# A change to a kernel

A Trainium2 kernel in raw Bass for eight cores. Each change is traced through the code before it is run; then its result is given, and at the end why.

## The inputs

The reference program's inputs, by name, type and shape, before any split over the cores:

~~~text
L0_attn_x: float32 [8, 512, 128]
L0_attn_Wq: float32 [128, 1024]
L0_attn_Wk: float32 [128, 1024]
L0_attn_Wv: float32 [128, 1024]
L0_attn_Wo: float32 [1024, 128]
L0_attn_rel_emb: float32 [32, 16]
L0_ffn_gate_w: float32 [2, 128]
L0_ffn_w1: float32 [2, 128, 512]
L0_ffn_b1: float32 [2, 512]
L0_ffn_w2: float32 [2, 512, 128]
L0_ffn_b2: float32 [2, 128]
L0_ffn_sw1: float32 [128, 512]
L0_ffn_sb1: float32 [512]
L0_ffn_sw2: float32 [512, 128]
L0_ffn_sb2: float32 [128]
L0_c: float32 [8, 128]
L0_wmod: float32 [128, 768]
~~~

## The kernel

This version passes the check below. Parts that the changes do not touch are left out, as marked.

~~~python
from contextlib import ExitStack
import numpy as np
import concourse.bass as bass
from concourse import mybir
F32 = mybir.dt.float32
F16 = mybir.dt.float16
BF16 = mybir.dt.bfloat16
ALU = mybir.AluOpType
ACT = mybir.ActivationFunctionType
AXX = mybir.AxisListType.X
CORES = 8
P = 128
S, D = 512, 128
H, DK = 16, 64
TPB = S // P
PAIRS = H // 2
RING = 3
HID, EXPERTS = 512, 3
HC = HID // P
CHUNKS = EXPERTS * HC
EPS = 1e-5
BUCKETS, EXACT = 32, 8
FAR = 91
BAND = 2 * FAR + P - 2
OFFS = 2 * (FAR + P - 2) + 1
M_ROW = DK
M_SCALE = 32.0
K_HI, Q_HI, K_LO, Q_LO = range(4)
FAR_ROW = M_ROW + 1
FAR_ROWS = 4 * TPB
B_ROWS = FAR_ROW + FAR_ROWS
HALF = H // 2
T_ID, T_HI, T_LO, T_HEAD = 0, P, P + 1, P + 2
T_C = T_HEAD + HALF
T_B1 = T_C + 1
T_B2 = T_B1 + 12
T_GATE = T_B2 + 3
T_REL = T_GATE + 2
T_COLS = T_REL + BUCKETS
PAIR_COLS = 4 * P
WQ, WK, WV, WO = 0, P, 2 * P, 3 * P
W1 = PAIRS * PAIR_COLS
# ... lines 43 to 48 stand in the diff
ACT_PARTS = ((0, 0), (0, 1))
# ... lines 50 to 55 stand in the diff
    return [kt for kt in range(TPB) if kt not in pool_lo_tiles(n, hh)]
def lo_count(tiles, n, hh):
    return sum(len(tiles(i, j)) for i in range(n + 1) for j in range(2) if (i, j) <= (n, hh))
def band_of(kt):
    first = P * kt - FAR + 1
    q0, q1 = max(0, first), min(S, first + BAND)
    return q0, q1, q0 - first
HALF_ORDER = ((0, 1, 2, 3), (1, 2, 3, 0))
HALF_TILES = [(half, hh, kt) for half in range(2) for hh in range(2) for kt in HALF_ORDER[half]]
def half_band(half, kt):
    q0, q1, c0 = band_of(kt)
    a, b = max(q0, half * S // 2), min(q1, (half + 1) * S // 2)
    return (a, b, c0 + a - q0) if a < b else None
def half_bands(j):
    return sum(half_band(half, kt) is not None for half, _, kt in HALF_TILES[:j + 1])
def bucket_of(n):
    a = abs(n)
    b = a if a < EXACT else EXACT + sum(a * a >= 64 * 2 ** j for j in range(1, EXACT))
    return b + (BUCKETS // 2 if n < 0 else 0)
def shape_constants():
    onehot = np.zeros((BUCKETS, OFFS), np.float32)
    for m in range(OFFS):
        onehot[bucket_of(OFFS // 2 - m), m] = 1
    select = np.zeros((BUCKETS, P), np.float32)
    masks = np.zeros((P, 2 + HALF), np.float32)
    indicator = np.zeros((P, S), np.float16)
    keyrows = np.zeros((1 + FAR_ROWS, S), np.float16)
# ... lines 83 to 97 left out
def adaln_program(nc, ins, consts, out):
    x_d = ins["x"].rearrange("(t p) d -> p t d", p=P)
# ... lines 100 to 103 left out
    with ctx:
        ctx.enter_context(nc.allow_non_contiguous_dma(reason="small transposed vectors"))
        def sb(name, shape, dt=F32):
            return ctx.enter_context(nc.sbuf_tensor(name, shape, dt))
        def sem(name):
            return ctx.enter_context(nc.semaphore(name))
        twin = [ctx.enter_context(nc.psum_tensor(f"twin{i}", [P, 2 * S], F32)) for i in range(4)]
        bank = [twin[i // 2][:, i % 2 * S:i % 2 * S + S] for i in range(8)]
# ... lines 112 to 116 left out
        w_raw = sb("w_raw", [P, WCOLS])
        wqk_hi = sb("wqk_hi", [P, PAIRS * 2 * P], F16)
        w2_hi = sb("w2_hi", [P, WCOLS - W2], F16)
        w_lo = sb("w_lo", [P, WCOLS], F16)
# ... lines 121 to 156 left out
        mod = sb("mod", [P, 6])
        gate_diag = sb("gate_diag", [P, 3 * P])
        out_rows = sb("out_rows", [P, 2 * P])
        wo_gated = sb("wo_gated", [P, 2 * P])
        gates = sb("gates", [P, 6])
        b2_sum = sb("b2_sum", [P, 2])
        b2g = sb("b2g", [P, 1])
        gate_step = sb("gate_step", [P, 1])
        ones = sb("ones", [P, P])
        idle = sb("idle", [P, S], BF16)
        gate32 = sb("gate32", [P, P])
        gate_hi = sb("gate_hi", [P, P], F16)
        gate_lo = sb("gate_lo", [P, P], F16)
        stats = sb("stats", [P, TPB * 6])
        mean_var = sb("mean_var", [P, TPB * 2])
        var_eps = sb("var_eps", [P, TPB])
        minus_half = sb("minus_half", [P, TPB])
        rstd = sb("rstd", [P, TPB])
        hid, hid_lo, xm = probs[:, 0:4 * S], probs_lo[:, 0:4 * S], probs_lo[:, 4 * S:8 * S]
        last_probs, last_lo = op_b[:, 0:16 * S].bitcast(F32), op_b[:, 16 * S:24 * S]
        (tables_in, buckets_in, x_in, wmod_in, wmod_rest_in, indicator_in, keyrows_in, max_keys_in, bias_out, far_out,
         far_in, stored) = map(sem, ("tables_in", "buckets_in", "x_in", "wmod_in", "wmod_rest_in", "indicator_in",
                                     "keyrows_in", "max_keys_in", "bias_out", "far_out", "far_in", "stored"))
        spread_a = [sem("spread_a0"), sem("spread_a1")]
        spread_b = [sem("spread_b0"), sem("spread_b1")]
        first_spread = sem("first_spread")
# ... lines 183 to 189 stand in the diff
            sem, ("exp_loaded", "silu", "mod_mm", "mod_out", "mod_ready"))
        rel_step, rel_turned, rel_mm, far_mm, bias_row = map(sem, ("rel_step", "rel_turned", "rel_mm", "far_mm", "bias_row"))
        far_step = sem("far_step")
        gates_ready, ffn_ready, gate_diff, gate_cast = sem("gates_ready"), sem("ffn_ready"), sem("gate_diff"), sem("gate_cast")
        wqk_hi_done, w_lo_pool = sem("wqk_hi_done"), sem("w_lo_pool")
        minus_filled, rest_done, qkv_lo_act = sem("minus_filled"), sem("rest_done"), sem("qkv_lo_act")
        proj_copied, qkv_lo_pool = sem("proj_copied"), sem("qkv_lo_pool")
        exp_band = sem("exp_band")
        ffn_hi_done, ffn_lo_done, hid_lo_pool = sem("ffn_hi_done"), sem("ffn_lo_done"), sem("hid_lo_pool")
        rows_copied, last_ctx_out, x_biased = sem("rows_copied"), sem("last_ctx_out"), sem("x_biased")
        ones_in_v, halves, idle_filled = sem("ones_in_v"), sem("halves"), sem("idle_filled")
        ln = [{k: sem(f"ln{ph}_{k}") for k in ("stats", "aggr", "eps", "rstd", "xn", "xT", "h32", "hi", "lo")}
              for ph in range(2)]
        (proj_done, scores_done, tops_done, top_done, topT_done, mrow_done, qkv_hi, qkv_lo, exp_done, band_done,
         lo_dve, lo_pool, pv_done, recip_done, norm_done, ctxT_done, ctx_out, wo_done) = map(
            sem, ("proj_done", "scores_done", "tops_done", "top_done", "topT_done", "mrow_done", "qkv_hi",
                  "qkv_lo", "exp_done", "band_done", "lo_dve", "lo_pool", "pv_done", "recip_done",
                  "norm_done", "ctxT_done", "ctx_out", "wo_done"))
        y_scaled = sem("y_scaled")
        diag_done, spread_gate, wo_ready = sem("diag_done"), sem("spread_gate"), sem("wo_ready")
        attn_out, resid, x_kept = sem("attn_out"), sem("resid"), sem("x_kept")
        gate_done, masked, up_done, hid_done, hid_lo_done, down_done, y_done = map(
            sem, ("gate_done", "masked", "up_done", "hid_done", "hid_lo_done", "down_done", "y_done"))
        block = ctx.enter_context(nc.Block())
        def st_bank(kt):
            return bank[kt % 2]
        PV, PROJ, TURN, WOUT = bank[4], bank[5], bank[6], bank[7]
        FIRST_BANKS = (bank[2], bank[3], TURN, bank[1])
# ... lines 218 to 222 left out
        def pv_bank(n, hh):
            return PROJ if n >= PAIRS - 2 and hh == 0 else PV
        LAST_PV = (PROJ, PV)
        RESID_BANKS = (bank[3], bank[2])
        GATE_BANK, MOE_BANKS = WOUT, (PV, TURN)
        UP_BANKS = (bank[0], bank[1], PROJ)
        LN_BANKS = ((bank[0], bank[1]), (PROJ, TURN))
        ROW_BANKS = (PROJ, TURN, TURN, TURN)
        LEFT, RIGHT = HALVES = slice(0, S // 2), slice(S // 2, S)
        LAST = PAIRS - 1
        def last_tile(hh, kt, a, b):
            return slice((hh * TPB + kt) * S + a, (hh * TPB + kt) * S + b)
# ... lines 235 to 242 left out
        PROJ_BANK = {(0, 1): PV, (1, 1): PV, (2, 1): PV}
        MOD_BANK, REL_BANK = bank[2], bank[3]
        def proj_bank(n, k):
            return PROJ_BANK.get((n, k), PROJ)
        def part(n, i):
            o = ((n % RING) * 4 + i) * S
            return slice(o, o + S)
# ... lines 250 to 272 left out
        def w_cols(n, part):
            o = n * PAIR_COLS + part
            return slice(o, o + P)
        def w_top(o, count=P):
            return w_raw[:, o:o + count].bitcast(BF16)[:, 1:2 * count:2]
# ... lines 278 to 284 left out
        def biases_in(queue, n):
            toeplitz = bass.AP(tensor=bias_scratch.tensor, offset=bias_scratch.offset + 2 * n * OFFS,
                               ap=[[1, P], [OFFS, 2], [1, BAND]])
            cols = slice(1 + 2 * n * BAND, 1 + 2 * (n + 1) * BAND)
            queue.dma_start(exp_bias[:, cols].rearrange("p (h c) -> p h c", h=2), toeplitz).then_inc(bias_in[n], 16)
        def row_tile(ph, t):
            return (x if ph == 0 else RESID_BANKS[2 * t // TPB])[:, t * P:t * P + P]
        @block.sync
        def _(sp):
            def load_pair(n, first=0, end=PAIR_COLS):
                cols = slice(n * PAIR_COLS + first, n * PAIR_COLS + end)
                sp.dma_start(w_raw[:, cols], ins["w"][:, cols]).then_inc(*pair_loaded(n, end - P))
            def key_rows(first, end, signal):
                sp.dma_start(op_b[M_ROW + first:M_ROW + end, :].rearrange("p (s c) -> p s c", c=2 * S)[:, :, S:2 * S],
                             consts["keyrows"][first:end, :].unsqueeze(1).to_broadcast([end - first, H, S])
                             ).then_inc(signal, 16)
            sp.dma_start(x[:, :].rearrange("p (t d) -> p t d", d=D), x_d).then_inc(x_in, 16)
            load_pair(0, 0, WV)
            sp.dma_start(buckets[:, :], consts["buckets"]).then_inc(buckets_in, 16)
            sp.dma_start(indicator[:, :], consts["indicator"]).then_inc(indicator_in, 16)
# ... lines 305 to 310 left out
            sp.dma_start(wmod[:, 2 * D:], ins["wmod"][:, 2 * D:]).then_inc(wmod_rest_in, 16)
            def max_row_in(rows, n, h):
                o = cols_b(n, h)
                return sp.dma_start(op_b[M_ROW:M_ROW + 1, o:o + S].rearrange("o (t c) -> o t c", c=P),
                                    rows[h * TPB:h * TPB + TPB, :])
            def max_rows_in(n):
                sp.wait_ge(mrow_done, n + 1)
                for h in range(n == 0, 2):
                    max_row_in(max_row, n, h).then_inc(mrow_in, 16)
            def spread_a_hi(n, h, signal):
                o, first = cols_a(n, h), part(n, K_HI).start
                sp.dma_start(op_a[0:DK, o:o + 2 * S], parts[h * DK:h * DK + DK, first:first + 2 * S]).then_inc(signal, 16)
            def spread_a_lo(n, h, signal):
                o, first = cols_a(n, h), part(n, K_HI).start
                source = parts[h * DK:h * DK + DK, first:first + 4 * S].rearrange("p (i c) -> p i c", c=S)
                sp.dma_start(op_a[DK:P, o:o + 2 * S].rearrange("p (i c) -> p i c", c=S),
                             source[:, K_HI:Q_LO + 1:Q_LO - K_HI, :]).then_inc(signal, 16)
            def spread_b_parts(n, h, signal):
                o, first = cols_b(n, h), part(n, Q_HI).start
                sp.dma_start(op_b[0:DK, o:o + 2 * S], parts[h * DK:h * DK + DK, first:first + 2 * S]).then_inc(signal, 16)
            def spread(n):
                sp.wait_ge(qkv_hi, nth(n, 1))
                for h in range(2):
                    spread_a_hi(n, h, spread_a[n % 2])
                sp.wait_ge(*lo_part_done(n, 0))
                for h in range(2):
                    spread_a_lo(n, h, spread_a[n % 2])
                sp.wait_ge(*lo_part_done(n, 1))
                for h in range(2):
                    spread_b_parts(n, h, spread_b[n % 2])
            sp.wait_ge(qkv_hi, nth(0, 1))
            spread_a_hi(0, 0, first_spread)
            sp.wait_ge(far_step, 8)
            sp.dma_start(far_scratch.rearrange("(g p) c -> p g c", g=2),
                         far_stage[:, :].rearrange("p (g c) -> p g c", g=2)).then_inc(far_out, 16)
            sp.wait_ge(bias_row, 1)
            sp.dma_start(bias_scratch, eb_row[:, :]).then_inc(bias_out, 16)
            spread_a_hi(0, 1, spread_a[0])
            sp.wait_ge(*lo_part_done(0, 0))
            spread_a_lo(0, 0, first_spread)
            sp.wait_ge(far_out, 16)
            sp.dma_start(op_b[FAR_ROW:B_ROWS, :].rearrange("p (s c) -> p s c", c=2 * S)[:, :, 0:S],
                         far_scratch.rearrange("(s p) c -> p s c", p=FAR_ROWS)).then_inc(far_in, 16)
            sp.wait_ge(*lo_part_done(0, 1))
            spread_b_parts(0, 0, first_spread)
            sp.wait_ge(first_mrow_done, 1)
            max_row_in(first_max_row, 0, 0).then_inc(first_mrow_in, 16)
            sp.wait_ge(bias_out, 16)
            biases_in(sp, 0)
            spread_a_lo(0, 1, spread_a[0])
            spread_b_parts(0, 1, spread_b[0])
            max_rows_in(0)
            spread(1)
            load_pair(4)
            for it in range(PAIRS):
                if it < LAST:
                    biases_in(sp, it + 1)
                if it + 5 < PAIRS:
                    load_pair(it + 5)
                if it < LAST:
# ... lines 371 to 380 stand in the diff
                sp.dma_start(out_d[:, tiles, :], x[:, HALVES[half]].rearrange("p (t d) -> p t d", d=D)).then_inc(stored, 16)
            sp.wait_ge(stored, 32)
        @block.gpsimd
        def _(pool):
            def inverse_std(ph, half):
                tiles = slice(2 * half, 2 * half + 2)
                pool.wait_ge(halves, 1)
                pool.wait_ge(ln[ph]["eps"], half + 1)
                pool.tensor_tensor(rstd[:, tiles], var_eps[:, tiles], minus_half[:, tiles],
                                   ALU.pow).then_inc(ln[ph]["rstd"], 1)
            def pair_weights_lo(n, first=0, end=PAIR_COLS):
                if first == 0:
                    pool.wait_ge(wqk_hi_done, n + 1)
                    o = n * PAIR_COLS
                    mm = pool.tensor_tensor(w_lo[:, o:o + WV], w_raw[:, o:o + WV], qk_hi(n, 0, 2), ALU.subtract)
                if end > WV:
                    pool.wait_ge(*pair_loaded(n, WV))
                    o = n * PAIR_COLS + WV
                    mm = pool.tensor_tensor(w_lo[:, o:o + P], w_raw[:, o:o + P], w_top(o), ALU.subtract)
                mm.then_inc(w_lo_pool, 1)
            def far_constants():
                both, lo, rows = far[:, 0:2], far[:, 2:4], far[:, 4:6]
                pool.wait_ge(far_step, 2)
                pool.tensor_copy(far_hi[:, :], both).then_inc(far_step, 1)
                pool.wait_ge(far_step, 3)
                pool.tensor_tensor(lo, both, far_hi[:, :], ALU.subtract).then_inc(far_step, 1)
                pool.tensor_scalar(rows, far_hi[:, :], part_hi, None, ALU.mult)
# ... lines 408 to 418 left out
                                       v_hi[:, o:o + 2 * TPB * VP].rearrange("p (a c) -> p a c", c=VP)[:, :, 0:DK],
                                       ALU.subtract).then_inc(qkv_lo_pool, 1)
                else:
                    pool.tensor_tensor(parts[:, part(n, LO_PART[k])], copy[:, :], parts[:, part(n, HI_PART[k])],
                                       ALU.subtract).then_inc(qkv_lo_pool, 1)
            pool.memset(v_hi[:, :].rearrange("p (a c) -> p a c", c=VP)[:, :, DK:VP], 1.0).then_inc(ones_in_v, 1)
            pool.memset(ones[:, :], 1.0)
            inverse_std(0, 0)
            inverse_std(0, 1)
            pair_weights_lo(0, 0, WV)
            pool.wait_ge(tables_in, 16)
            far_constants()
            pair_weights_lo(0, WV)
            pair_weights_lo(1)
            pair_weights_lo(2)
            lo_part(1, 1)
            def lower_parts(n, hh):
                for kt in pool_lo_tiles(n, hh):
                    o = (hh * TPB + kt) * S
                    pool.wait_ge(exp_done, 8 * n + 4 * hh + kt + 1)
                    pool.wait_ge(band_done, 8 * n + 4 * hh + kt + 1)
                    pool.tensor_tensor(probs_lo[:, o:o + S], probs[:, o:o + S],
                                       probs[:, o:o + S].bitcast(BF16)[:, 1:2 * S:2],
                                       ALU.subtract).then_inc(lo_pool, 1)
            def ffn_weights_lo(k):
                block = FFN_ORDER[k]
# ... lines 445 to 451 stand in the diff
                    top = w2_hi[:, o - W2:o - W2 + PAIR_COLS]
                pool.tensor_tensor(w_lo[:, cols], w_raw[:, cols], top, ALU.subtract).then_inc(ffn_lo_done, 1)
            def gate_difference():
                pool.tensor_tensor(gate_step[:, :], gateT[:, 1:2], gateT[:, 0:1], ALU.subtract).then_inc(gate_diff, 1)
                pool.tensor_tensor(b2_sum[:, 0:1], b2T[:, 0:1], b2T[:, 1:2], ALU.add)
                pool.drain()
                pool.tensor_tensor(b2_sum[:, 1:2], b2_sum[:, 0:1], b2T[:, 2:3], ALU.add)
            def expert_constants():
                pool.wait_ge(gate_cast, 2)
                pool.tensor_tensor(gate_lo[:, :], gate32[:, :], gate_hi[:, :], ALU.subtract)
                pool.wait_ge(gates_ready, 1)
                pool.tensor_scalar(b2g[:, :], gates[:, 1:2], b2_sum[:, 1:2], None, ALU.mult).then_inc(ffn_ready, 1)
            for it in range(LAST):
                if it == 4:
                    gate_difference()
                if it == LAST - 1:
                    expert_constants()
                lower_parts(it, 0)
                if it + 3 < PAIRS:
                    pair_weights_lo(it + 3)
                if it == LAST - 2:
                    ffn_weights_lo(0)
                if it == LAST - 1:
                    ffn_weights_lo(1)
                    ffn_weights_lo(2)
                lower_parts(it, 1)
            ffn_weights_lo(3)
            def last_lower_part(half, hh, i):
                kt = HALF_ORDER[half][i]
                j = HALF_TILES.index((half, hh, kt))
                cols = last_tile(hh, kt, half * S // 2, (half + 1) * S // 2)
                pool.wait_ge(exp_done, 8 * LAST + j + 1)
                pool.wait_ge(band_done, 8 * LAST + half_bands(j))
                pool.tensor_tensor(last_lo[:, cols], last_probs[:, cols],
                                   last_probs[:, cols].bitcast(BF16)[:, 1:S:2], ALU.subtract).then_inc(lo_pool, 1)
            def hidden_lo(j):
                o = (j % 4) * S
                if j >= 4:
                    pool.wait_ge(down_done, j - 3)
                pool.wait_ge(hid_done, j + 1)
                pool.tensor_tensor(hid_lo[:, o:o + S // 2], hid[:, o:o + S // 2],
                                   hid[:, o:o + S // 2].bitcast(BF16)[:, 1:S:2], ALU.subtract).then_inc(hid_lo_pool, 1)
            def residual_with_bias(half):
                pool.wait_ge(x_kept, half + 1)
                pool.wait_ge(rows_copied, 1)
                rows = x[:, HALVES[half]].rearrange("p (t d) -> p t d", d=D)
                pool.tensor_tensor(rows, rows, out_rows[:, P:2 * P].unsqueeze(1).to_broadcast([P, TPB // 2, D]),
                                   ALU.add).then_inc(x_biased, 1)
# ... lines 500 to 513 stand in the diff
            hidden_lo(11)
            residual_with_bias(1)
            hidden_lo(15)
            hidden_lo(19)
            hidden_lo(23)
        @block.scalar
        def _(act):
            act.dma_start(tables[:, :], ins["tables"]).then_inc(tables_in, 16)
            act.dma_start(wmod[:, 0:2 * D], ins["wmod"][:, 0:2 * D]).then_inc(wmod_in, 16)
            act.wait_ge(halves, 1)
            act.activation(cT[:, 2:3], minus_half[:, 0:1], ACT.Exp).then_inc(exp_loaded, 1)
            act.wait_ge(tables_in, 16)
            act.activation(cT[:, 1:2], tables[:, T_C:T_C + 1], ACT.Exp, scale=-1.0).then_inc(silu, 1)
            act.activation(minus_ident[:, :], ident, ACT.Copy, scale=-1.0).then_inc(minus_filled, 1)
            def qk_weights_hi(n):
                act.wait_ge(*pair_loaded(n, WQ))
                o = n * PAIR_COLS
# ... lines 531 to 537 stand in the diff
                s, psum = ln[ph], LN_BANKS[ph][half]
                act.wait_ge(s["xT"], half + 1)
                if ph == 0 and half == 1:
                    act.wait_ge(s["h32"], 1)
                if ph == 1:
                    act.wait_ge(s["xT"], 4)
                act.activation(hT_hi[:, HALVES[half]], psum[:, HALVES[half]], ACT.Identity,
                               bias=mod[:, shift:shift + 1], scale=mod[:, scale:scale + 1]).then_inc(s["hi"], 1)
            def modulate_tile_hi(t, shift, scale):
                s, rows = ln[1], slice(t * P, t * P + P)
                act.wait_ge(s["xT"], t + 1)
                if t == 1:
                    act.wait_ge(s["h32"], 1)
                act.activation(hT_hi[:, rows], ROW_BANKS[t][:, rows], ACT.Identity,
                               bias=mod[:, shift:shift + 1], scale=mod[:, scale:scale + 1]).then_inc(s["hi"], 1)
            qk_weights_hi(0)
            act.wait_ge(mod_ready, 1)
            modulate_hi(0, 0, 0, 1)
            modulate_hi(0, 1, 0, 1)
            def exponentials(n, hh, kts):
                for kt in kts:
                    if kt == 0 and n > 0:
                        act.wait_ge(pv_done, 2 * n - 1 + hh)
                        act.wait_ge(lo_dve, lo_count(dve_lo_tiles, n - 1, hh))
                        act.wait_ge(lo_pool, lo_count(pool_lo_tiles, n - 1, hh))
                    o = (hh * TPB + kt) * S
                    act.wait_ge(scores_done, 8 * n + 4 * hh + kt + 1)
                    q0, q1, _ = band_of(kt)
                    for a, b in ((0, q0), (q1, S)):
                        if a < b:
                            outside = act.activation(probs[:, o + a:o + b], st_bank(kt)[:, a:b], ACT.Exp)
                    outside.then_inc(exp_done, 1)
                    act.activation(st_bank(kt)[:, q0:q1], st_bank(kt)[:, q0:q1], ACT.Exp).then_inc(exp_band, 1)
# ... lines 571 to 593 left out
            def context_out(n):
                act.wait_ge(ctxT_done, n + 1)
                act.activation(ctxT[:, :], TURN[:, :], ACT.Copy).then_inc(ctx_out, 1)
# ... lines 597 to 604 left out
            act.activation(first_max_row[:, :], bank[0][0:TPB, 0:P], ACT.Copy,
                           scale=-1.0 / M_SCALE).then_inc(first_mrow_done, 1)
            pair_hi_part(1, 0)
            pair_hi_part(1, 1)
            max_rows_out(0)
            qk_weights_hi(2)
            copy_projection(1, 1)
            exponentials(0, 0, (0, 1))
            pair_hi_part(2, 0)
            exponentials(0, 0, (2,))
            pair_hi_part(2, 1)
            exponentials(0, 0, (3,))
            qk_weights_hi(3)
            act.wait_ge(ones_in_v, 1)
            v_hi_part(0)
            exponentials(0, 1, (0,))
            max_rows_out(1)
            exponentials(0, 1, (1,))
            v_hi_part(1)
            exponentials(0, 1, (2, 3))
            v_hi_part(2)
            for it in range(1, LAST):
                project = it + 2 < PAIRS
                exponentials(it, 0, (0, 1))
                if project:
                    pair_hi_part(it + 2, 0)
                if it + 3 < PAIRS:
                    qk_weights_hi(it + 3)
                if it == LAST - 1:
                    act.wait_ge(ffn_ready, 1)
# ... lines 635 to 650 stand in the diff
                    act.activation(gate32[:, :], ones[:, :], ACT.Copy, scale=gate_step[:, 0:1]).then_inc(gate_cast, 1)
                if 4 <= it < 7:
                    ffn_weights_hi(it - 4)
            def last_exponentials(half, hh, tiles):
                for kt in tiles:
                    j = HALF_TILES.index((half, hh, kt))
                    q0, q1 = half * S // 2, (half + 1) * S // 2
                    band = half_band(half, kt)
                    a, b = band[:2] if band else (q0, q0)
                    act.wait_ge(scores_done, 8 * LAST + j + 1)
                    for c, d in ((q0, a), (b, q1)):
                        if c < d:
                            outside = act.activation(last_probs[:, last_tile(hh, kt, c, d)], st_bank(j)[:, c:d], ACT.Exp)
                    outside.then_inc(exp_done, 1)
                    if band:
                        act.activation(st_bank(j)[:, a:b], st_bank(j)[:, a:b], ACT.Exp).then_inc(exp_band, 1)
            def last_context_out(half):
                act.wait_ge(ctxT_done, PAIRS + half)
                act.activation(last_ctxT[:, HALVES[half]], TURN[:, HALVES[half]], ACT.Copy).then_inc(last_ctx_out, 1)
            def keep_residual(half):
                act.wait_ge(ln[1]["xn"], 2 * half + 2)
                act.activation(x[:, HALVES[half]], RESID_BANKS[half][:, HALVES[half]], ACT.Copy).then_inc(x_kept, 1)
            act.wait_ge(pv_done, 2 * LAST - 1)
            last_exponentials(0, 0, HALF_ORDER[0])
            act.wait_ge(wo_ready, 1)
            act.activation(out_rows[:, :], TURN[:, P:3 * P], ACT.Copy).then_inc(rows_copied, 1)
            act.wait_ge(wo_done, PAIRS - 2)
# ... lines 678 to 680 left out
            context_out(LAST - 1)
# ... lines 682 to 705 left out
        @block.vector
        def _(dve):
# ... lines 708 to 721 left out
            def modulated_rows(ph, half, shift, scale):
# ... lines 723 to 726 left out
                psum, cols = LN_BANKS[ph][half], HALVES[half]
                dve.tensor_scalar(h32[:, cols], psum[:, cols], mod[:, scale:scale + 1], mod[:, shift:shift + 1],
                                  ALU.mult, ALU.add).then_inc(ln[ph]["h32"], 1)
            def modulated_tile(t, shift, scale):
                rows = slice(t * P, t * P + P)
# ... lines 732 to 807 left out
            def tops(n, t):
                if t == 0:
                    dve.wait_ge(topT_done, n)
                dve.wait_ge(tops_done, 8 * n + 2 * t + 2)
                dve.reduce_max(row_max[:, t:t + TPB + 1:TPB], s_twin(n, t)[:, :].rearrange("p (h c) -> p h c", c=S),
                               AXX).then_inc(top_done, 2)
# ... lines 814 to 827 left out
            def pair_lo_part(n, k):
                dve.wait_ge(qkv_hi, nth(n, k))
                dve.tensor_tensor(parts[:, part(n, LO_PART[k])], proj_bank(n, k)[:, :], parts[:, part(n, HI_PART[k])],
                                  ALU.subtract).then_inc(qkv_lo, 1)
# ... lines 832 to 838 left out
            def gate_out_weights():
# ... lines 840 to 842 left out
                weights = w_raw[:, (LAST - 1) * PAIR_COLS:(LAST + 1) * PAIR_COLS].rearrange("p (n c) -> p n c", n=2)
# ... lines 844 to 852 left out
            def normalise(n, hh, tiles=slice(0, TPB)):
# ... lines 854 to 863 left out
            pair_lo_part(1, 0)
            dve.wait_ge(mod_mm, 2)
            dve.tensor_copy(mod[:, 2:6], bank[1][:, 2:6]).then_inc(mod_out, 1)
            def scaled_context(n, hh):
                reciprocals(n, hh)
                normalise(n, hh)
            tops(1, 0)
            tops(1, 1)
            band(0, 0, 0)
            tops(1, 2)
            band(0, 0, 1)
            pair_lo_part(2, 0)
            band(0, 0, 2)
            tops(1, 3)
            band(0, 0, 3)
            pair_lo_part(2, 1)
            v_lo_part(0)
            band(0, 1, 0)
            tops(2, 0)
            band(0, 1, 1)
            v_lo_part(1)
            band(0, 1, 2)
            band(0, 1, 3)
            tops(2, 1)
            v_lo_part(2)
            for it in range(1, LAST - 1):
                scaled_context(it - 1, 0)
                if it == 3:
                    gates_from_mod()
                band(it, 0, 0)
                band(it, 0, 1)
# ... lines 895 to 905 stand in the diff
                v_lo_part(it + 2)
                band(it, 1, 3)
                tops(it + 2, 1)
            n = LAST - 1
            scaled_context(n - 1, 0)
            band(n, 0, 0)
# ... lines 912 to 919 stand in the diff
            lo(n, 1, TPB - 1)
            def last_band(half, hh, kt):
                j = HALF_TILES.index((half, hh, kt))
                if j == 0:
                    dve.wait_ge(bias_in[LAST], 16)
                q0, q1, c0 = half_band(half, kt)
                g2 = (2 * LAST + hh + 1) * BAND
                dve.wait_ge(exp_band, 8 * LAST + half_bands(j))
                dve.tensor_tensor(last_probs[:, last_tile(hh, kt, q0, q1)], st_bank(j)[:, q0:q1],
                                  exp_bias[:, g2 - c0:g2 - c0 - (q1 - q0):-1], ALU.mult).then_inc(band_done, 1)
            def last_lower_part(half, hh):
                kt = HALF_ORDER[half][TPB - 1]
                j = HALF_TILES.index((half, hh, kt))
                cols = last_tile(hh, kt, half * S // 2, (half + 1) * S // 2)
                dve.wait_ge(exp_done, 8 * LAST + j + 1)
                dve.tensor_tensor(last_lo[:, cols], last_probs[:, cols],
                                  last_probs[:, cols].bitcast(BF16)[:, 1:S:2], ALU.subtract).then_inc(lo_dve, 1)
            def last_scaled_context(half):
                pv = LAST_PV[half][:, 0:TPB * (DK + 1)].rearrange("p (t c) -> p t c", c=DK + 1)
                dve.wait_ge(pv_done, 2 * LAST + half + 1)
                dve.wait_ge(norm_done, 2 * LAST + half)
                dve.reciprocal(recip[:, :].unsqueeze(2), pv[:, :, DK:DK + 1]).then_inc(recip_done, 1)
                dve.wait_ge(recip_done, 2 * LAST + half + 1)
                dve.wait_ge(ctxT_done, LAST)
                rows = slice(half * TPB // 2, (half + 1) * TPB // 2)
                for hh in range(2):
                    own = slice(hh * TPB // 2, (hh + 1) * TPB // 2)
# ... lines 947 to 957 left out
            def mask(half, e, k):
                dve.wait_ge(gate_done, half + 1)
                o, cols = (2 * e + k) * S, HALVES[half]
                src = (hT_hi, hT_lo)[k]
                dve.scalar_tensor_tensor(xm[:, o + cols.start:o + cols.stop], GATE_BANK[:, cols], 0.0, src[:, cols],
# ... lines 963 to 1023 left out
        @block.tensor
        def _(pe):
            def keep_warm(o, count):
                for _ in range(count):
                    pe.matmul(o[:, :], idle[:, 0:P], idle[:, :], start=True, stop=True)
            pe.wait_ge(idle_filled, 1)
            keep_warm(PV, WARM_HEAD[0])
# ... lines 1031 to 1040 left out
            def modulation(i):
                o = MOD_BANK if i < 2 else bank[1]
# ... lines 1043 to 1045 left out
            keep_warm(PV, WARM_HEAD[1])
# ... lines 1047 to 1050 left out
            keep_warm(PV, WARM_HEAD[2])
# ... lines 1052 to 1055 left out
            keep_warm(PV, WARM_HEAD[3])
# ... lines 1057 to 1068 left out
            def v_passes(n, start):
                c = w_cols(n, WV)
                pe.wait_ge(*pair_split(n, WV))
                for t in range(TPB):
                    rows = slice(t * P, t * P + P)
# ... lines 1074 to 1078 left out
            def project(n, k):
                wait_bank(n, k)
                (v_passes(n, True) if k == 2 else q_or_k_passes(n, k, True)).then_inc(proj_done, 1)
# ... lines 1082 to 1099 left out
            def first_rough_scores(hh, t):
# ... lines 1101 to 1106 left out
                head, q = slice(hh * DK, hh * DK + DK), part(0, Q_HI).start + t * P
                pe.matmul(FIRST_BANKS[t][:, :], parts[head, q:q + P], parts[head, part(0, K_HI)],
                          start=True, stop=True).then_inc(tops_done, 1)
            def rough_scores(n, t):
# ... lines 1111 to 1119 left out
                for hh in range(2):
                    head = slice(hh * DK, hh * DK + DK)
                    pe.matmul(s_bank(n, t, hh)[:, :], parts[head, q:q + P], parts[head, part(n, K_HI)],
                              start=True, stop=True).then_inc(tops_done, 1)
            def scores(n, hh, kt):
                idx = 8 * n + 4 * hh + kt
                if idx >= 2:
                    pe.wait_ge(exp_done, idx - 1)
                    pe.wait_ge(band_done, idx - 1)
                if (n, hh, kt) == (0, 0, 0):
                    pe.wait_ge(first_spread, 3 * 16)
                elif kt == 0 and hh == (n == 0):
                    pe.wait_ge(*spread_a_done(n))
                if (n, hh, kt) == (0, 0, 1):
                    pe.wait_ge(mod_out, 1)
                a, b = cols_a(n, hh), cols_b(n, hh)
                keys, queries = op_a[:, a + kt * P:a + kt * P + P], op_a[:, a + S:a + 2 * S]
                pe.matmul(st_bank(kt)[:, :], keys, queries, start=True, stop=False)
                if kt == 0 and hh == 0:
                    if n == 0:
                        pe.wait_ge(first_mrow_in, 16)
                    else:
                        pe.wait_ge(*spread_b_done(n))
                        pe.wait_ge(mrow_in, 32 * n + 16)
                if (n, hh, kt) == (0, 1, 0):
                    pe.wait_ge(*spread_b_done(0))
                    pe.wait_ge(mrow_in, 16)
                keys, queries = op_b[0:B_ROWS, b + S + kt * P:b + S + kt * P + P], op_b[0:B_ROWS, b:b + S]
                pe.matmul(st_bank(kt)[:, :], keys, queries, start=False, stop=True).then_inc(scores_done, 1)
# ... lines 1149 to 1184 left out
            def last_scores(half, hh, kt):
                j = HALF_TILES.index((half, hh, kt))
                cols = HALVES[half]
# ... lines 1188 to 1196 left out
                pe.matmul(st_bank(j)[:, cols], op_a[:, a + kt * P:a + kt * P + P],
                          op_a[:, a + S + cols.start:a + S + cols.stop], start=True, stop=False)
# ... lines 1199 to 1201 left out
                pe.matmul(st_bank(j)[:, cols], op_b[0:B_ROWS, b + S + kt * P:b + S + kt * P + P],
                          op_b[0:B_ROWS, b + cols.start:b + cols.stop], start=False, stop=True).then_inc(scores_done, 1)
            def attend_last(half):
# ... lines 1205 to 1208 left out
                for hh in range(2):
                    for i, kt in enumerate(HALF_ORDER[half]):
# ... lines 1211 to 1213 left out
                        for t in range(TPB // 2):
                            o = (hh * TPB // 2 + t) * (DK + 1)
                            first = half * S // 2 + t * P
                            cols = last_tile(hh, kt, first, first + P)
                            p_hi = last_probs[:, cols].bitcast(BF16)[:, 1:2 * P:2]
# ... lines 1219 to 1221 left out
                            mm = pe.matmul(out_all, last_lo[:, cols], vh, start=False,
# ... lines 1223 to 1235 left out
            def out_product(n):
                o = n * PAIR_COLS + WO
                pe.wait_ge(ctx_out, n + 1)
                pe.matmul(WOUT[:, :], w_raw[:, o:o + P], ctxT[:, :], start=n == 0, stop=n == LAST - 2).then_inc(wo_done, 1)
            def token_product(n, half):
                source = ctxT if n < LAST else last_ctxT
                for t in range(half * TPB // 2, (half + 1) * TPB // 2):
                    cols = slice(t * P, t * P + P)
                    mm = pe.matmul(RESID_BANKS[half][:, cols], source[:, cols],
# ... lines 1245 to 1268 left out
            keep_warm(TURN, WARM_HEAD[4])
# ... lines 1270 to 1277 left out
            pe.transpose(bank[0][0:TPB, 0:P], row_max[:, 0:TPB], ident).then_inc(first_topT_done, 1)
# ... lines 1279 to 1281 left out
            project(1, 0)
            project(1, 1)
# ... lines 1284 to 1290 left out
            rough_scores(1, 0)
            pe.wait_ge(bias_row, 1)
            rough_scores(1, 1)
            keep_warm(bank[0], WARM_HEAD[5])
            pe.wait_ge(keyrows_in, 16)
            pe.wait_ge(max_keys_in, 16)
            pe.wait_ge(far_in, 16)
            scores(0, 0, 0)
            scores(0, 0, 1)
            rough_scores(1, 2)
            project(2, 0)
            scores(0, 0, 2)
            rough_scores(1, 3)
            project(2, 1)
            scores(0, 0, 3)
            project(0, 2)
            rough_scores(2, 0)
            scores(0, 1, 0)
            turn_tops(1)
            scores(0, 1, 1)
            project(1, 2)
            scores(0, 1, 2)
            rough_scores(2, 1)
            scores(0, 1, 3)
            attend(0, 0)
            project(2, 2)
            FRONT, BACK = range(TPB // 2), range(TPB // 2, TPB)
# ... lines 1318 to 1326 stand in the diff
                scores(it, 0, 2)
# ... lines 1328 to 1345 stand in the diff
                    rough_scores(it + 2, 1)
                attend(it, 0, BACK)
            pe.wait_ge(diag_done, 3)
            pe.wait_ge(ctx_out, LAST - 1)
            pe.matmul(TURN[:, 0:3 * P], ones[:, :], gate_diag[:, :], start=True, stop=True).then_inc(spread_gate, 1)
            last_scores(0, 0, 0)
            out_product(LAST - 2)
            last_scores(0, 0, 1)
            last_scores(0, 0, 2)
            attend(LAST - 1, 1, FRONT)
            last_scores(0, 0, 3)
            attend(LAST - 1, 1, BACK)
            keep_x(0)
            last_scores(0, 1, 0)
            last_scores(0, 1, 1)
            keep_x(1)
            add_attention(0)
            turn_context(LAST - 1)
            last_scores(0, 1, 2)
            last_scores(0, 1, 3)
            add_attention(1)
            pe.wait_ge(ctx_out, LAST)
            token_product(LAST - 1, 0)
            last_scores(1, 0, 1)
            last_scores(1, 0, 2)
            attend_last(0)
            last_scores(1, 0, 3)
            last_scores(1, 0, 0)
            token_product(LAST - 1, 1)
            turn_last_context(0)
            last_scores(1, 1, 1)
            last_scores(1, 1, 2)
# ... lines 1378 to 1383 stand in the diff
                c, half = j % CHUNKS, j // CHUNKS
                cols = HALVES[half]
                e = (2, 0, 1)[c // HC]
                w = W1 + e * HID + (c % HC) * P
                if e == 2:
                    x_hi, x_lo = hT_hi[:, cols], hT_lo[:, cols]
                else:
                    x_hi, x_lo = (xm[:, (2 * e + k) * S + cols.start:(2 * e + k) * S + cols.stop] for k in range(2))
                    if c % HC == 0:
                        pe.wait_ge(masked, 4 * half + 2 * e + 2)
                hb = UP_BANKS[j % 3][:, 0:S // 2]
                if c % HC == 0 and half == 0:
                    pe.wait_ge(ffn_lo_done, 2 * c // HC + 1)
                if j == 2:
                    pe.wait_ge(ln[1]["h32"], 2)
                if j >= 3:
                    pe.wait_ge(hid_done, j - 2)
                if "hi" in passes:
                    pe.matmul(hb, w_top(w), x_hi, start=True, stop=False)
                    pe.matmul(hb, w_lo[:, w:w + P], x_hi, start=False, stop=False)
                if "lo" in passes:
                    pe.matmul(hb, w_top(w), x_lo, start=False, stop=True).then_inc(up_done, 1)
            def down(j):
                c, half = j % CHUNKS, j // CHUNKS
                e = (2, 0, 1)[c // HC]
                w = W2 + (e * HC + c % HC) * D
                o = (j % 4) * S
# ... lines 1411 to 1417 left out
                w_hi = w2_hi[:, w - W2:w - W2 + P]
# ... lines 1419 to 1428 left out
            def gate_passes(half, parts):
                cols = HALVES[half]
                if "hi" in parts:
                    pe.matmul(GATE_BANK[:, cols], gate_hi[:, :], hT_hi[:, cols], start=True, stop=False)
                    pe.matmul(GATE_BANK[:, cols], gate_lo[:, :], hT_hi[:, cols], start=False, stop=False)
                if "lo" in parts:
                    pe.matmul(GATE_BANK[:, cols], gate_hi[:, :], hT_lo[:, cols], start=False, stop=True).then_inc(gate_done, 1)
# ... lines 1436 to 1475 left out
def kernel(**inputs):
# ... lines 1477 to 1489 left out
    handles = {name: nc.dram_tensor(name, v.shape, mybir.dt.from_np(v.dtype), kind="ExternalInput").ap()
               for name, v in per_core[0].items()}
    ins = {name[3:]: h for name, h in handles.items() if name.startswith("in_")}
    consts = {name[6:]: h for name, h in handles.items() if name.startswith("const_")}
    out = nc.dram_tensor("out_y", (S, D), F32, kind="ExternalOutput").ap()
    adaln_program(nc, ins, consts, out)
    r = run_bass_kernel_spmd(nc, per_core, core_ids=list(range(CORES)))
    return np.stack([r.results[b]["out_y"] for b in range(CORES)])
~~~

## The check

Each version is built for the chip and then run in the instruction-level simulator with its race detector on. The run must end, and the outputs must be finite and agree with the reference within bounds. A version can fail by a data race, a semaphore race, a deadlock, NaN or inf, wrong values, a read of memory that it has not written, or a refusal by the build. The simulator fills memory that was never written with NaN and refuses most reads of bytes that still belong to an earlier tile. The race detector takes semaphore waits and drains, with what follows from them, as order. Queue order serves between TensorE's matmuls and transposes, except in the row-tile case below; on another engine it does not order a compute instruction's write after an earlier compute instruction's read, whatever the distance. It also counts as data races, when nothing orders them, two engines on one PSUM bank and 32-partition quadrant, reads included; two matmuls from different row tiles of one tiling mode into one bank and quadrant; and two Pool instructions in which different Q7 cores both read or both write the same 16 partitions, the cores being counted from each operand's start partition. A wait on an engine's compute instruction covers its earlier compute instructions. Most reads of SBUF or PSUM bytes last written under another tensor's name are refused, padding included.

## Change 1, to the kernel above

~~~diff
--- before.py
+++ after.py
@@ -43,6 +43,7 @@
 W2 = W1 + EXPERTS * HID
 WCOLS = W2 + EXPERTS * HC * D
 FFN_BLOCKS = (WCOLS - W1) // PAIR_COLS
+WARM_TAIL = (4,)
 WARM_HEAD = (11, 3, 2, 2, 4, 3)
 POOL_LO = ((0, 1, 2, 3), (0, 1, 2, 3))
 POOL_LO_BUT_LAST = ((0, 1, 2, 3), (0, 1, 2))
@@ -50,6 +51,7 @@
 POOL_PARTS = ((1, 1),)
 FFN_ORDER = (2, 5, 0, 3, 1, 4)
 POOL_HIDDEN = (7, 11, 15, 19, 23)
+FFN_LOADS = {1: (5,), 2: (2,), 3: (3,), 4: (0,), 5: (4, 1)}
 def pool_lo_tiles(n, hh):
     return {PAIRS - 2: POOL_LO_BUT_LAST}.get(n, POOL_LO)[hh]
 def dve_lo_tiles(n, hh):
@@ -183,7 +185,7 @@
         bias_in = [sem(f"bias_in{k}") for k in range(PAIRS)]
         w_in = [sem(f"w_in{k}") for k in range(PAIRS)]
         first_vo_in = sem("first_vo_in")
-        ffn_in = [sem("ffn_in0"), sem("ffn_in1")]
+        ffn_in = [sem(f"ffn_in{k}") for k in range(FFN_BLOCKS)]
         mrow_in = sem("mrow_in")
         first_topT_done, first_mrow_done, first_mrow_in = map(sem, ("first_topT_done", "first_mrow_done", "first_mrow_in"))
         exp_loaded, silu, mod_mm, mod_out, mod_ready = map(
@@ -371,10 +373,9 @@
                     max_rows_in(it + 1)
                 if it + 2 < PAIRS:
                     spread(it + 2)
-                if it == 1:
-                    sp.dma_start(w_raw[:, W1:W2], ins["w"][:, W1:W2]).then_inc(ffn_in[0], 16)
-                if it == 2:
-                    sp.dma_start(w_raw[:, W2:WCOLS], ins["w"][:, W2:WCOLS]).then_inc(ffn_in[1], 16)
+                for k in FFN_LOADS.get(it, ()):
+                    cols = slice(W1 + k * PAIR_COLS, W1 + (k + 1) * PAIR_COLS)
+                    sp.dma_start(w_raw[:, cols], ins["w"][:, cols]).then_inc(ffn_in[k], 16)
             for half in range(2):
                 tiles = slice(half * TPB // 2, (half + 1) * TPB // 2)
                 sp.wait_ge(y_done, half + 1)
@@ -445,7 +446,7 @@
                 o = W1 + block * PAIR_COLS
                 cols = slice(o, o + PAIR_COLS)
                 if o < W2:
-                    pool.wait_ge(ffn_in[0], 16)
+                    pool.wait_ge(ffn_in[block], 16)
                     top = w_top(o, PAIR_COLS)
                 else:
                     pool.wait_ge(ffn_hi_done, k // 2 + 1)
@@ -500,14 +501,13 @@
             for hh in range(2):
                 for i in range(TPB - 1):
                     last_lower_part(0, hh, i)
+                ffn_weights_lo(4 + hh)
             for i in range(TPB - 1):
                 last_lower_part(1, 0, i)
             last_lower_part(1, 1, 0)
             inverse_std(1, 0)
             last_lower_part(1, 1, 1)
             last_lower_part(1, 1, 2)
-            ffn_weights_lo(4)
-            ffn_weights_lo(5)
             inverse_std(1, 1)
             residual_with_bias(0)
             hidden_lo(7)
@@ -531,7 +531,7 @@
                 act.activation(qk_hi(n, 0, 2), w_raw[:, o:o + WV], ACT.Copy).then_inc(wqk_hi_done, 1)
             def ffn_weights_hi(k):
                 o = (FFN_ORDER[2 * k + 1] - FFN_BLOCKS // 2) * PAIR_COLS
-                act.wait_ge(ffn_in[1], 16)
+                act.wait_ge(ffn_in[FFN_ORDER[2 * k + 1]], 16)
                 act.activation(w2_hi[:, o:o + PAIR_COLS], w_raw[:, W2 + o:W2 + o + PAIR_COLS],
                                ACT.Copy).then_inc(ffn_hi_done, 1)
             def modulate_hi(ph, half, shift, scale):
@@ -635,16 +635,15 @@
                     for i, scale in enumerate((gates[:, 0:1], gates[:, 1:2], b2g[:, 0:1])):
                         act.activation(gate_diag[:, i * P:i * P + P], ident, ACT.Copy, scale=scale).then_inc(diag_done, 1)
                 exponentials(it, 0, (2, 3))
-                exponentials(it, 1, (0,))
                 if project:
                     pair_hi_part(it + 2, 1)
+                exponentials(it, 1, (0,))
                 max_rows_out(it + 1)
                 exponentials(it, 1, (1,))
-                context_out(it - 1)
-                exponentials(it, 1, (2,))
                 if project:
                     v_hi_part(it + 2)
-                exponentials(it, 1, (3,))
+                context_out(it - 1)
+                exponentials(it, 1, (2, 3))
                 if it == 5:
                     act.wait_ge(gate_diff, 1)
                     act.activation(gate_hi[:, :], ones[:, :], ACT.Copy, scale=gate_step[:, 0:1]).then_inc(gate_cast, 1)
@@ -895,11 +894,11 @@
                 tops(it + 1, 2)
                 pair_lo_part(it + 2, 0)
                 band(it, 0, 2)
+                tops(it + 1, 3)
                 band(it, 0, 3)
-                tops(it + 1, 3)
+                pair_lo_part(it + 2, 1)
                 scaled_context(it - 1, 1)
                 band(it, 1, 0)
-                pair_lo_part(it + 2, 1)
                 band(it, 1, 1)
                 tops(it + 2, 0)
                 band(it, 1, 2)
@@ -912,8 +911,8 @@
             band(n, 0, 1)
             tops(LAST, 2)
             band(n, 0, 2)
+            tops(LAST, 3)
             band(n, 0, 3)
-            tops(LAST, 3)
             scaled_context(n - 1, 1)
             for kt in range(TPB):
                 band(n, 1, kt)
@@ -1318,9 +1317,9 @@
             for it in range(1, LAST):
                 more = it + 2 < PAIRS
                 scores(it, 0, 0)
+                scores(it, 0, 1)
                 if it >= 2:
                     out_product(it - 2)
-                scores(it, 0, 1)
                 rough_scores(it + 1, 2)
                 if more:
                     project(it + 2, 0)
@@ -1328,18 +1327,18 @@
                 attend(it - 1, 1, FRONT)
                 scores(it, 0, 3)
                 rough_scores(it + 1, 3)
+                if more:
+                    project(it + 2, 1)
                 attend(it - 1, 1, BACK)
                 scores(it, 1, 0)
-                if more:
-                    project(it + 2, 1)
                 turn_tops(it + 1)
                 scores(it, 1, 1)
                 if more:
                     rough_scores(it + 2, 0)
+                if more:
+                    project(it + 2, 2)
                 turn_context(it - 1)
                 scores(it, 1, 2)
-                if more:
-                    project(it + 2, 2)
                 attend(it, 0, FRONT)
                 scores(it, 1, 3)
                 if more:
@@ -1378,6 +1377,7 @@
             residual(0)
             last_scores(1, 1, 3)
             last_scores(1, 1, 0)
+            keep_warm(bank[0], WARM_TAIL[0])
             turn_rows(1, 0)
             attend_last(1)
             def up(j, passes=("hi", "lo")):
~~~

### Trace

1. Hunks in the diff's order.
 - Constants `WARM_TAIL = (4,)` and `FFN_LOADS`.
 - `ffn_in` grows from two semaphores to `FFN_BLOCKS`.
 - SP: two large FFN loads become six block loads into `w_raw`, spread over it = 1..5.
 - Pool: `ffn_weights_lo` waits on `ffn_in[block]`; blocks k = 4, 5 move into the half-0 loop.
 - ACT: `ffn_weights_hi` waits on one block; `pair_hi_part(it+2,1)`, `v_hi_part` and `context_out` move.
 - DVE: `tops(it+1,3)` and `pair_lo_part(it+2,1)` move earlier; `tops(LAST,3)` too.
 - PE: `out_product`, `project(it+2,1)`, `project(it+2,2)` move; `keep_warm(bank[0], 4)` is added after `last_scores(1,1,0)`.

2. Do the block loads cover the same bytes? W1 = 8·512 = 4096, W2 = 4096 + 3·512 = 5632, WCOLS = 5632 + 12·128 = 7168, so `FFN_BLOCKS` = 3072/512 = 6. `FFN_LOADS` gives 5, 2, 3, 0, then 4 and 1: each block once. Blocks 0..2 lie in W1..W2, 3..5 above. Each semaphore gets one 16, so a wait for 16 means that all data landed. Covered.

3. Do the readers wait on the right block? `FFN_ORDER` is (2,5,0,3,1,4).
 - `ffn_weights_hi(0..2)` uses order[1], [3], [5] = 5, 3, 4 and waits on `ffn_in` of that index.
 - `ffn_weights_lo` k = 0, 2, 4 takes blocks 2, 0, 1 through `ffn_in[block]`. k = 1, 3, 5 takes 5, 3, 4 through `ffn_hi_done` ≥ 1, 2, 3, and ACT raised that only after its own load wait.
 - PE `up`: c = 0, 4, 8 waits `ffn_lo_done` ≥ 1, 3, 5, with e = 2, 0, 1, which are blocks 2, 0, 1 at k = 0, 2, 4. The counts agree.

4. Can the later loads starve ACT or Pool? At SP it = 5 the queue passes `max_rows_in(6)` (raised by ACT's `max_rows_out(6)` in it = 5) and `spread(7)` (parts of pair 7, made in it = 5), then issues blocks 4 and 1. ACT first needs block 4 in `ffn_weights_hi(2)` at the end of it = 6. Block 0 is issued at it = 4 and first needed by Pool in it = 6. Neither side waits on the other in a cycle.

5. Pool: `ffn_weights_lo(4)` and `(5)` now sit after the half-0 tiles of hh 0 and 1. Their needs are block 1 and `ffn_hi_done` 3, both raised by queues ahead of the last pair. Different `w_lo` columns are written. No cycle.

6. Does the moved K projection deadlock the three queues? Middle trip it = 3: PE order is scores(3,0,3), rough_scores(4,3), project(5,1), attend(2,1,BACK), scores(3,1,0). ACT does exponentials(3,0,(2,3)), then `pair_hi_part(5,1)`, then exponentials(3,1,(0,)). DVE does tops(4,3), band(3,0,3), pair_lo_part(5,1), scaled_context(2,1).
 - scores(3,0,3) needs exponentials and bands up to tile 1 of this head, both earlier on their queues.
 - DVE `tops(4,3)` needs rough_scores(4,3), which comes after attend FRONT; the normalising of (2,0) that frees PV precedes it as `scaled_context(it-1,0)`.
 - `scaled_context(2,1)` needs attend BACK, which PE issues after project(5,1). Inside `wait_bank` the wait is left out; PROJ's previous user is part (5,0), whose readers precede on ACT and DVE.
 For it = 1 the pattern is the same with pair 3; for it = 6 `more` and `project` are false. No cycle in the printed lines.

7. V projection: PE issues project(it+2,2) before `turn_context(it-1)`, ACT runs `v_hi_part(it+2)` before `context_out(it-1)`. The orders match. `context_out` overwrites `ctxT` after `ctxT_done`; PE raises it in `turn_context(it-1)`, behind out_product(it-2) in queue order, so the earlier read of `ctxT` is done (matmuls complete in program order). That holds also with out_product one place later.

8. The new PE instructions: `keep_warm(bank[0], WARM_TAIL[0])`. `keep_warm` is `pe.matmul(o[:, :], idle[:, 0:P], idle[:, :], start=True, stop=True)`, four times, with no wait inside. It writes all 512 columns on 128 partitions of bank 0. What else lives there? `st_bank(j)` is `bank[j % 2]`, so the question is which score tiles precede.

9. Indices by hand: `HALF_TILES` lists half 0 as j = 0..7; half 1, hh 0 as kt 1,2,3,0 = j 8..11; hh 1 as kt 1,2,3,0 = j 12..15. So `last_scores(1, 1, 3)` is j = 14, bank 0, and `last_scores(1, 1, 0)` is j = 15, bank 1. The PE queue is therefore: scores j = 14 into bank 0 (RIGHT columns), scores j = 15 into bank 1, four idle matmuls over bank 0.

10. Who reads tile 14, and when? ACT `last_exponentials` waits `act.wait_ge(scores_done, 8 * LAST + j + 1)`, that is 71, and reads `st_bank(j)[:, c:d]`. kt = 3 has first = 384 − 90 = 294, so its band is 294..512: ACT reads columns 256..294 outside it, then exponentiates 294..512 in place in bank 0. DVE `last_band` then reads the same columns after `exp_band`. All this comes after scores 14 complete.

11. Is there a wait that holds the idle matmuls behind those readers? Between scores 14 and `keep_warm` stands only `last_scores(1,1,0)`. Its waits lie in lines left out (1188–1196 and 1199–1201). Writing bank 1 requires the readers of j = 13 to be finished; in the printed `scores` the form is `pe.wait_ge(exp_done, idx - 1)`, two tiles back. For j = 15 that gives 70, tiles to 13, leaving tile 14 open. Nothing in the printed lines asks for tile 14 here; the wait that does belongs naturally to `attend_last(1)`, which stands after `keep_warm` and `turn_rows(1, 0)`.

12. Consequence: PE writes bank 0 while ACT reads and writes it and DVE reads it, on every quadrant. The Trainium skill's page on PSUM says that two engines on one bank and quadrant at once raise `PSUM_COLLISION`, with reads returning wrong data. Even without collision, `start=True` replaces the scores by idle products, so tile 14's probabilities would be wrong. The earlier `keep_warm(bank[0], WARM_HEAD[5])` precedes any `scores`, so it is no precedent.

13. Remaining places: `tops(LAST,3)` before `band(n,0,3)` needs rough_scores(7,3), which PE issues in it = 6 after scores(6,0,3); no cycle. Four more semaphores add no memory.

14. Weighing: the loads, counts and reordered queues close; the unordered overwrite of bank 0 does not. It depends on no rare schedule, since nothing printed orders it. The only escape is a stronger unseen wait in `last_scores`. The forecast is that the race detector stops at the idle matmuls against ACT's or DVE's access to bank 0, before any comparison of values.

Verdict before the run: it fails with a data race (chance of passing: 9 in 100).

### Result

The version failed with a data race.

~~~text
PsumBankConflict: PSUM bank conflict (core 0): PE WRITE(twin0) and the earlier Activation WRITE(twin0) both use PSUM bank 0, partitions 0-31, and nothing orders them: the earlier instruction is Activation instruction #238 and engine PE is only synchronized with Activation instructions through #236.
Prior Instruction I-912 : ACT Activation out=[dt.float32@twin0_set+294:[[1024, 128], [1, 218]]] in=[dt.float32@twin0_set+294:[[1024, 128], [1, 218]], 0, 1, 0] func=ActivationFunctionType.Exp  update:S[exp_band]++1
Current Instruction I-3156 :  PE Matmult out=[dt.float32@twin0_set:[[1024, 128], [1, 512]]] in=[dt.bfloat16@idle_set:[[512, 128], [1, 512]], dt.bfloat16@idle_set:[[512, 128], [1, 128]]] start_tensor_calc=True stop_tensor_calc=True tile_size=(128, 128) tile_position=(0, 0) 
~~~

## Trying a fix

Step 11 found it. Instruction #238 is tile 14's in-place exponential (I-912, columns 294 to 511); PE is synchronized only through #236, likely tile 13's band exponential. `keep_warm(bank[0], WARM_TAIL[0])` needs a free bank; `WOUT` likely is one, and needs no new wait.

~~~diff
--- before.py
+++ after.py
@@ -1378,5 +1378,5 @@
             last_scores(1, 1, 3)
             last_scores(1, 1, 0)
-            keep_warm(bank[0], WARM_TAIL[0])
+            keep_warm(WOUT, WARM_TAIL[0])
             turn_rows(1, 0)
             attend_last(1)
~~~

No score tile of `st_bank` lives in `WOUT`. Its sums end with `out_product(LAST - 2)`, and its next printed use is the gate product, on the same TensorE queue. The reader that raises `attn_out` is left out, as is the wait in `add_attention`; a likely wait there for both halves orders the four idle matmuls after that reader. An unseen later reader of `WOUT` is the main risk. No count or wait changes, so no new deadlock arises. Chance of passing: 84 in 100.

The patched version passed the check.

The run confirms that moving the filler off bank 0 cures the fault: the four idle matmuls still run, now in `WOUT`, and no wait was added. It does not show which left-out wait orders them after the last reader of `WOUT`; the try guessed at that, and the patched version was not run on a chip. Nothing of the change is given up. Waits for tile 14's `exp_done` and `band_done` before a bank 0 filler would be another cure; they would hold the TensorE queue until ACT and DVE are done with that tile.

## Why change 1 failed

The deciding rule, from the check's text and the Trainium skill's PSUM page, is that two engines on one bank and quadrant must be ordered. A chip would be harmed: a collision raises `PSUM_COLLISION` with dropped writes or wrong reads, and without one the idle products can replace scores not yet read. Before the change these lines were protected because no filler stood between the last score calls and `turn_rows(1, 0)`.

The trace in hindsight. The forecast of the trace was right. Steps 9 to 11 decided it. Step 11 rested on left-out waits of `last_scores`, inferring tile 14 open from the form in `scores`; the message settles that doubt. Step 6 left `wait_bank` unseen and step 7 the body of `turn_context`; the patched version keeps those reorderings, so the simulator's check is met by them. The overwritten probabilities of step 12 were not seen in a run, as the checker stopped first; the patched version has no filler on bank 0 at that place.

To carry over. When filler matmuls without waits are added, find the last tile in their PSUM bank and the wait on the TensorE queue that covers its last reader or in-place writer; a wait covering the tile before it is not enough.
